# Transformer block with ReLU attention, layer norms and trigonometric feed-forward weights

A Trainium2 kernel in raw Bass, and a series of changes to it. Each change is traced through the code, then its result is given.

The kernel handles 2048 tokens of width 128 in four passes of 512 queries, each pass having 64 steps: 4 groups of 4 heads by 16 key tiles. In a step PE writes the four heads' scores into two of the three rotating PSUM pairs `sc`, ScalarE and VectorE apply ReLU into the four-slot ring `w_buf`, and PE accumulates the values into `pv` two steps later. Most of the projections, normalisations, residuals and feed-forward work runs as hooks placed between steps, each at a `(g, k)` position of an engine's own loop. Every engine has its own instruction stream. Counting semaphores such as `scores`, `relu` and `rep_ready` order the streams, and same-engine dependences are also waited for through semaphores such as `stats_own`.

## The inputs

The reference program's inputs, by name, type and shape:

~~~text
L0_attn_x: float32 [1, 2048, 128]
L0_attn_w_qkv: float32 [128, 384]
L0_attn_w_out: float32 [128, 128]
L0_attn_b_out: float32 [128]
L0_attn_gamma: float32 [128]
L0_attn_beta: float32 [128]
L0_ffn_theta: float32 [128, 128]
L0_ffn_phi: float32 [128, 128]
L0_ffn_theta_noise: float32 [128, 128]
L0_ffn_phi_noise: float32 [128, 128]
~~~

## The kernel

This version passes the check below. Parts that the changes do not touch are left out, as marked.

~~~python
import math
from contextlib import ExitStack
import concourse.bass as bass
from concourse import mybir
F32 = mybir.dt.float32
F32R = mybir.dt.float32r
ALU = mybir.AluOpType
ACT = mybir.ActivationFunctionType
P = 128
S, D, H = 2048, 128, 16
HD = D // H
NT = S // P
TPC = 4
NC = NT // TPC
CW = TPC * P
G = 4
HPG = H // G
VW = 32
STEPS = G * NT
W_STEPS = 4
WARM_UP = 7
PSUM_PAIRS = 3
LAG = 2
FIRST_BOTH_LATE = ((4, 11, 13, 15), (3, 8, 10, 12, 14), (3, 5, 8, 10), (5, 8, 11, 13))
DVE_BOTH_LATE = ((), (), (12,), (3,))
BOTH_LATE = ((3, 7, 11, 13, 15), (3, 5, 7, 9, 11, 15), (3, 7, 11, 15), (3, 7, 11, 15))
LN_EPS = 1e-5
DEN_EPS = 1e-6 * math.sqrt(HD)
TWO_PI = 2 * math.pi
ROUND = 1.5 * 2.0**23
TWO_PI_PARTS = (6.28125, 0.0019340515136718750, TWO_PI - 6.28125 - 0.0019340515136718750)
PI_BELOW = 3.1415925
NORM_SEQ = 2
POST_SEQ = 7
class Own:
    def __init__(self, engine, sem, base=0):
        self.engine, self.sem, self.base, self.n = engine, sem, base, 0
    def later(self, instruction):
        self.n += 1
        instruction.then_inc(self.sem, 1)
    def wait(self):
        self.engine.wait_ge(self.sem, self.base + self.n)
    def __call__(self, instruction):
        self.later(instruction)
        self.wait()
def block_kernel(nc, x, w_qkv, w_out, b_out, gamma, beta, theta, phi, theta_noise, phi_noise, out):
# ... lines 47 to 49 left out
    with ctx:
        def sb(name, shape, dt=F32):
            return ctx.enter_context(nc.sbuf_tensor(name, shape, dt))
        def sem(name):
            return ctx.enter_context(nc.semaphore(name))
# ... lines 55 to 82 left out
        pv_dram = nc.dram_tensor("pv_dram", [G, HPG, VW, CW], F32).ap()
        inverse_dram = nc.dram_tensor("inverse_dram", [H, CW], F32).ap()
# ... lines 85 to 110 left out
        eps_dram = nc.dram_tensor("eps_dram", [NT, P], F32).ap()
# ... lines 112 to 117 left out
        sc = [ctx.enter_context(nc.psum_tensor(f"sc{i}", [P, 2, CW], F32)) for i in range(PSUM_PAIRS)]
        pv = [ctx.enter_context(nc.psum_tensor(f"pv{i}", [P, CW], F32)) for i in range(2)]
# ... lines 120 to 216 left out
        def k_turn(c):
            return (4, 1, 2, 3)[c]
        def chunk(c):
            return bass.ds(c * TPC, TPC)
# ... lines 221 to 233 left out
            def sl(self):
                return slice(self.lo, self.lo + self.tiles)
            def cols(self):
                return slice(self.lo * P, (self.lo + self.tiles) * P)
            def all(self):
                return range(self.lo, self.lo + self.tiles)
            def rows(self):
                return bass.ds(self.j * TPC + self.lo, self.tiles)
            def pieces(self):
                if self.half is None:
                    return [(2 * self.j + i, range(2 * i, 2 * i + 2), pv[1]) for i in range(2)]
                return [(2 * (self.j + self.half) + i, range(self.lo + i, self.lo + i + 1), bank)
                        for i, bank in enumerate((self.o_bank, self.y_bank))]
        def pair_bank(c, s, late):
            return (2 * (STEPS * c + s) + late) % PSUM_PAIRS
        def act_takes_both(c, s):
            return s % NT in (BOTH_LATE if c else FIRST_BOTH_LATE)[s // NT]
        def dve_takes_both(c, s):
            return c == 0 and s % NT in DVE_BOTH_LATE[s // NT]
        def row(v, d):
            return v[:, :].unsqueeze(1).to_broadcast([P, d, D])
        with nc.Block() as block:
            @block.sync
            def _(sp):
                def replicate_q(c, g):
                    for j in range(4):
                        src = q_lo if j % 2 else q_hi
                        sp.dma_start(
                            q_rep[j:P:4, g, :].bitcast(F32),
                            src[32 * g:32 * g + 32, bass.ds(c * CW, CW)].bitcast(F32),
                        ).then_inc(q_loaded[g], 16)
# ... lines 265 to 271 left out
                def store(part):
                    sp.wait_ge(x2_ready, part.n + 1 if part.half is None else part.j + 2 * part.half + 2)
                    sp.dma_start(out_v[:, part.rows(), :], x2[:, part.sl(), :]).then_inc(stored, 16)
# ... lines 275 to 296 left out
                def next_queries(c, g):
                    if c == 0:
                        sp.wait_ge(q_lo_ready, c + 2)
                    for s in scores:
                        sp.wait_ge(s, STEPS * c + NT * (g + 1))
                    replicate_q(c + 1, g)
# ... lines 303 to 345 left out
            def _(pool):
# ... lines 347 to 354 left out
                def pad_v(g):
                    heads = slice(HPG * g, HPG * (g + 1))
                    nc.gpsimd.memset(v_sb[:, :, heads, HD + 1:VW], 0.0).then_inc(v_pad, 1)
                pad_v(0)
                def means(c):
                    return mv[:, chunk(c), 0:1].to_broadcast([P, TPC, D])
# ... lines 361 to 402 left out
                def mean_again(part):
                    pool.wait_ge(x1_ready, part.n + 1)
                    nc.gpsimd.tensor_tensor(x2[:, part.sl(), :], x1[:, part.sl(), :],
                                            mv[:, part.rows(), 0:1].to_broadcast([P, part.tiles, D]),
                                            ALU.add).then_inc(mean_back, 1)
# ... lines 408 to 417 left out
                def centred_tail():
# ... lines 419 to 428 left out
                    nc.gpsimd.tensor_tensor(x_tail[:, 0, :, :], xn[:, last, :], row(bias_tail, TPC),
                                            ALU.add).then_inc(x_tail_centred, 1)
                    pool.wait_ge(x_tail_centred, 1)
                    nc.gpsimd.tensor_tensor(x_tail[:, 1, :, :], x_tail[:, 0, :, :], row(gamma_b, TPC),
                                            ALU.mult).then_inc(tail_ready, 1)
                nc.gpsimd.memset(eps_col[:, :], LN_EPS).then_inc(eps_ready, 1)
                scale_o(0, G)
# ... lines 436 to 448 left out
            def _(act):
                def root(c):
                    act.wait_ge(var_ready, c + 1)
                    nc.scalar.activation(rstd[:, chunk(c)], inv_var[:, chunk(c)], ACT.Sqrt).then_inc(rstd_ready, 1)
                def take_xT(c):
                    act.wait_ge(xT_done, c + 2)
                    nc.scalar.copy(xT[:, c * CW:(c + 1) * CW], xT_bank[c]).then_inc(xT_ready, 1)
                def take_k(c):
                    act.wait_ge(k_done, k_turn(c))
                    nc.scalar.copy(k_hi[:, c * CW:(c + 1) * CW], k_bank[c]).then_inc(k_hi_ready, 1)
                def take_q(c):
                    act.wait_ge(q_done, c + 1)
                    nc.scalar.copy(q_hi[:, c * CW:(c + 1) * CW], q_bank[c]).then_inc(q_hi_ready, 1)
                def take_v(c):
                    act.wait_ge(v_done, c + 1)
                    act.wait_ge(var_ready, c + 1)
                    nc.scalar.activation(v_sb[:, chunk(c), :, HD],
                                         inv_var[:, chunk(c)].unsqueeze(2).to_broadcast([P, TPC, H]), ACT.Sqrt)
                    for t in range(TPC):
                        n = c * TPC + t
                        last = nc.scalar.activation(v_sb[:, n, :, 0:HD],
                                                    v_bank[c][:, t * P:(t + 1) * P].rearrange("p (h d) -> p h d", h=H),
                                                    ACT.Copy, scale=inv_var[:, n:n + 1])
                    last.then_inc(v_ready, 1)
                def take_head(head, bank, n, ready, cols):
                    act.wait_ge(rep_done, n + 1)
                    nc.scalar.copy(head[:, cols], bank[:, cols]).then_inc(ready, 1)
                act.dma_start(x_sb[:, 2:TPC, :], x_v[:, 2:TPC, :]).then_inc(x_second, 16)
                act.wait_ge(ident_ready, 1)
                nc.scalar.activation(spare_act[:, :], ident[:, 0:1], ACT.Sqrt)
                for half in range(2):
                    act.wait_ge(xT_done, half + 1)
                    cols = slice(half * 2 * P, (half + 1) * 2 * P)
                    nc.scalar.copy(xT[:, cols], xT_bank[0][:, half, 0:2 * P]).then_inc(xT_ready, 1)
                take_xT(1)
                take_head(q_head, pv[0][:, :], 0, q_head_ready, slice(0, CW))
                take_head(k_head, sc[2][:, 1, :], 1, k_head_ready, slice(0, CW))
                take_v(0)
                def relu_step(c, s):
                    early, late = sc[pair_bank(c, s, 0)], sc[pair_bank(c, s, 1)]
                    act.wait_ge(scores[0], STEPS * c + s + 1)
                    none = dve_takes_both(c, s)
                    nc.scalar.activation(w_buf[:, s % W_STEPS, 0, :], early[:, 0, :],
                                         ACT.Relu).then_inc(relu[0], 2 if none else 1)
                    if none:
                        return
                    act.wait_ge(scores[1], STEPS * c + s + 1)
                    n = 2 if act_takes_both(c, s) else 1
                    nc.scalar.activation(w_buf[:, s % W_STEPS, 2:2 + n, :], late[:, 0:n, :],
                                         ACT.Relu).then_inc(relu[0], 1)
                def take_pv(m, bank):
                    act.wait_ge(pv_done, m + 1)
                    act.wait_ge(pv_saved, 16 * m)
                    nc.scalar.copy(pv_sb[:, :], bank[:, :]).then_inc(pv_out, 1)
                def trig():
                    act.wait_ge(angles_ready, 1)
                    nc.scalar.activation(ffn_w[:, :, :], angles[:, 0:2, :], ACT.Sin).then_inc(trig_done, 1)
                def sine_table():
                    act.wait_ge(angles_ready, 1)
                    nc.scalar.activation(spare_act[:, :], angles[:, 0, 0:1], ACT.Sin)
                def sqrt_table():
                    nc.scalar.activation(spare_act[:, :], rstd[:, 0:1], ACT.Sqrt)
                def take_oT(part):
                    last = slice((G - 1) * HPG * HD, P)
                    act.wait_ge(oT_done, part.half + 1)
                    nc.scalar.copy(oT[last, part.cols()],
                                   part.o_bank[last, 0:part.tiles * P]).then_inc(oT_ready, 1)
                def post_root(part):
                    act.wait_ge(iv_ready[0], part.n + 1)
                    nc.scalar.activation(rs_p[:, part.sl()], iv_p[:, 0, part.sl()], ACT.Sqrt).then_inc(rs_ready, 1)
                def take_x1T(part):
                    act.wait_ge(x1T_done, part.n + 1)
                    nc.scalar.copy(x1T[:, part.cols()], part.x1_bank[:, 0:part.tiles * P]).then_inc(x1T_ready, 1)
                def square(part, i):
                    n, tiles, bank = part.pieces()[i]
                    act.wait_ge(ffn_done, n + 1)
                    nc.scalar.activation(sq[:, tiles.start:tiles.stop, :, :].rearrange("p t c d -> p (t c d)"),
                                         bank[:, 0:len(tiles) * 2 * D], ACT.Square).then_inc(sq_ready, 1)
                def magnitude(part, i):
                    n, tiles, _ = part.pieces()[i]
                    if i == 0:
                        act.wait_ge(iv_ready[1], part.n + 1)
                    act.wait_ge(sum_ready, n + 1)
                    for t in tiles:
                        last = nc.scalar.activation(mag[:, t, :], mag[:, t, :], ACT.Sqrt, scale=iv_p[:, 1, t:t + 1])
                    last.then_inc(mag_ready, 1)
                def after_pass(j):
                    part = Part(j)
                    return [((1, 4), lambda: post_root(part)), ((1, 13), lambda: take_x1T(part)),
                            ((2, 5), lambda: square(part, 0)), ((2, 9), lambda: square(part, 1)),
                            ((2, 13), lambda: magnitude(part, 0)), ((3, 5), lambda: magnitude(part, 1))]
                def run_pass(c, hooks):
                    for g in range(G):
                        for k in range(NT):
                            relu_step(c, NT * g + k)
                            if k == 1 and not c == g == 0:
                                take_pv(G * c + g - 1, pv[(g + 1) % 2])
                            for at, hook in hooks:
                                if at == (g, k):
                                    hook()
                run_pass(0, [((0, 0), lambda: take_k(1)), ((0, 1), lambda: take_xT(2)),
                             ((0, 2), lambda: take_v(1)), ((0, 3), lambda: take_k(2)), ((0, 4), lambda: take_xT(3)),
                             ((0, 5), lambda: take_k(3)), ((0, 6), lambda: take_k(0)), ((0, 7), lambda: take_q(0)),
                             ((0, 8), lambda: take_v(2)), ((0, 10), lambda: take_v(3)),
                             ((0, 12), lambda: root(0)), ((0, 12), lambda: root(1)),
                             ((0, 13), lambda: root(2)), ((0, 13), lambda: root(3)),
                             ((1, 8), lambda: take_q(1)), ((2, 8), lambda: take_q(2)),
                             ((3, 8), lambda: take_q(3)), ((2, 12), sine_table), ((2, 14), trig), ((3, 3), sqrt_table)])
                for c in range(1, NC):
                    run_pass(c, after_pass(c - 1))
                halves = [Part(NC - 1, 0), Part(NC - 1, 1)]
                act.wait_ge(pv_done, G * NC)
                act.wait_ge(pv_saved, 16 * (G * NC - 1))
                for part in halves:
                    nc.scalar.copy(pv_sb[:, part.cols()], pv[1][:, part.cols()]).then_inc(pv_out, 1)
                def tail_root(part):
                    act.wait_ge(tail_var, part.half + 1)
                    nc.scalar.activation(std_p[:, part.sl()], mv_p[:, part.sl(), 1], ACT.Sqrt,
                                         bias=eps_col[:, :]).then_inc(tail_std, 1)
                act.wait_ge(eps_ready, 1)
                for stage in (take_oT, tail_root, take_x1T):
                    for part in halves:
# ... lines 571 to 576 left out
            def _(dve):
# ... lines 578 to 585 left out
                rows(nc.vector.tensor_scalar_mul(low_rows[:, :], low_rows[:, :], -1.0))
                def statistics(c):
                    dve.wait_ge(x_loaded[c], 16)
                    for t in range(c * TPC, (c + 1) * TPC):
                        if t == 2:
                            dve.wait_ge(x_second, 16)
                        last = nc.vector.bn_stats(stats[:, t, :], x_sb[:, t, :])
                    last.then_inc(stats_own, 1)
                def variance(c):
                    dve.wait_ge(stats_own, c + 1)
                    for t in range(c * TPC, (c + 1) * TPC):
                        last = nc.vector.bn_aggr(mv[:, t, :], stats[:, t, :])
                    own(last)
                    own(nc.vector.tensor_scalar_add(var_eps[:, chunk(c)], mv[:, chunk(c), 1], LN_EPS))
                    nc.vector.reciprocal(inv_var[:, chunk(c)], var_eps[:, chunk(c)]).then_inc(var_ready, 1)
                def low_part(lo, hi, hi_ready, lo_ready, c, bank, turn):
                    cols = slice(c * CW, (c + 1) * CW)
                    dve.wait_ge(hi_ready, turn)
                    nc.vector.tensor_tensor(lo[:, cols], bank, hi[:, cols].bitcast(F32),
                                            ALU.subtract).then_inc(lo_ready, 1)
                def take_k(c):
                    low_part(k_lo, k_hi, k_hi_ready, k_lo_ready, c, k_bank[c], k_turn(c))
                def take_q(c):
                    low_part(q_lo, q_hi, q_hi_ready, q_lo_ready, c, q_bank[c], c + 1)
                def low_rows_of(out, head, bank, n, ready, cols):
                    dve.wait_ge(ready, 1)
                    nc.vector.scalar_tensor_tensor(out=out[:, cols], in0=head[:, cols].bitcast(F32),
                                                   scalar=low_rows[:, n:n + 1], in1=bank[:, cols], op0=ALU.mult, op1=ALU.add).then_inc(rep_ready, 1)
                def take_weights():
                    centred_w = sc[2][:, 1, 0:3 * D].rearrange("p (h c d) -> p c h d", h=H, c=3)
                    dve.wait_ge(w_centred, 1)
                    for n in range(2):
                        nc.vector.tensor_copy(w_rep[:, n, :].rearrange("p (h d j) -> p h d j", h=HPG, j=4),
                                              centred_w[:, n, 0:HPG].unsqueeze(3).to_broadcast([P, HPG, HD, 4])
                                              ).then_inc(w_rep_ready, 1)
                    nc.vector.tensor_copy(w3[:, :, :].rearrange("p c (h d) -> p c h d", h=H),
                                          centred_w).then_inc(w3_ready, 1)
                statistics(0)
                take_weights()
                statistics(1)
                variance(0)
                low_rows_of(q_rep[:, 0, :], q_head, pv[0][:, :], 0, q_head_ready, slice(0, CW))
                low_rows_of(k_rep[:, 0, 0:CW], k_head, sc[2][:, 1, :], 1, k_head_ready, slice(0, P))
                low_rows_of(k_rep[:, 0, 0:CW], k_head, sc[2][:, 1, :], 1, k_head_ready, slice(P, CW))
                def relu_step(c, s):
                    early, late = sc[pair_bank(c, s, 0)], sc[pair_bank(c, s, 1)]
                    both = act_takes_both(c, s)
                    dve.wait_ge(scores[0], STEPS * c + s + 1)
                    nc.vector.tensor_scalar(w_buf[:, s % W_STEPS, 1, :], early[:, 1, :],
                                            0.0, None, ALU.max).then_inc(relu[1], 2 if both else 1)
                    if not both:
                        dve.wait_ge(scores[1], STEPS * c + s + 1)
                        n = 0 if dve_takes_both(c, s) else 1
                        nc.vector.tensor_scalar(w_buf[:, s % W_STEPS, 2 + n:4, :], late[:, n:2, :],
                                                0.0, None, ALU.max).then_inc(relu[1], 1)
                def normalise(half, bank, tiles):
                    own = Own(dve, norm_own, NORM_SEQ * half)
                    n = tiles.stop - tiles.start
# ... lines 644 to 651 left out
                    nc.vector.tensor_tensor(
                        o_sb[:, tiles, (G - 1) * HPG * HD:].rearrange("p t (i d) -> p t i d", i=HPG),
                        pvT[:, :, :, 0:HD], den[:, tiles, :].unsqueeze(3).to_broadcast([P, n, HPG, HD]),
                        ALU.mult).then_inc(normed, 1)
                def invert_sums(c, groups):
                    rows = slice(0, HPG * HD * groups)
                    own = Own(dve, inverse_own, c)
                    dve.wait_ge(sums_loaded, 16 * (c + 1))
                    if c > 0:
                        dve.wait_ge(inverse_saved, 16 * c)
                    dve.wait_ge(eps_loaded, 16 * NC)
                    own(nc.vector.tensor_tensor(sums[rows, :], sums[rows, :], eps_spread[rows, c, :], ALU.add))
                    nc.vector.reciprocal(inverse[rows, :], sums[rows, :]).then_inc(inverse_ready, 1)
                def trig_angles(own):
                    both = angles[:, 0:2, :]
                    def add_noise():
                        dve.wait_ge(angles_loaded, 64)
                        own(nc.vector.tensor_tensor(both, both, angles[:, 2:4, :], ALU.add))
                    def in_turns():
                        nc.vector.tensor_scalar(turns[:, 0, :], angles[:, 0, :], 1 / TWO_PI, 0.25, ALU.mult, ALU.add)
                        own(nc.vector.tensor_scalar(turns[:, 1, :], angles[:, 1, :], 1 / TWO_PI, None, ALU.mult))
                    def whole_turns():
                        own(nc.vector.tensor_scalar_add(turns[:, :, :], turns[:, :, :], ROUND))
                        own(nc.vector.tensor_scalar_add(turns[:, :, :], turns[:, :, :], -ROUND))
                    def subtract(part):
                        own(nc.vector.scalar_tensor_tensor(out=both, in0=turns[:, :, :], scalar=-part, in1=both,
                                                           op0=ALU.mult, op1=ALU.add))
                    def clamp():
                        own(nc.vector.tensor_scalar_add(angles[:, 0, :], angles[:, 0, :], math.pi / 2))
                        nc.vector.tensor_scalar(both, both, PI_BELOW, -PI_BELOW, ALU.min,
                                                ALU.max).then_inc(angles_ready, 1)
                    return [add_noise, in_turns, whole_turns,
                            *(lambda part=part: subtract(part) for part in TWO_PI_PARTS), clamp]
                def residual(part):
                    dve.wait_ge(proj_done, part.n + 1)
                    nc.vector.tensor_tensor(
                        y[:, part.sl(), :],
                        part.y_bank[:, 0:part.tiles * P].rearrange("p (t d) -> p t d", t=part.tiles),
                        xn[:, part.rows(), :], ALU.add).then_inc(y_ready, 1)
                    dve.wait_ge(y_ready, part.n + 1)
                def post_stats(part, src):
                    for t in part.all():
                        last = nc.vector.bn_stats(stats_p[:, t, :], src[:, t, :])
                    part.chain(last)
                def post_inverse(part, norm):
                    nc.vector.memset(spare[:, :], 0.0)
                    for t in part.all():
                        last = nc.vector.bn_aggr(mv_p[:, t, :], stats_p[:, t, :])
                    part.chain(last)
                    part.chain(nc.vector.tensor_scalar_add(iv_p[:, norm, part.sl()], mv_p[:, part.sl(), 1], LN_EPS))
                    nc.vector.reciprocal(iv_p[:, norm, part.sl()],
                                         iv_p[:, norm, part.sl()]).then_inc(iv_ready[norm], 1)
                def times_gamma(part):
                    for t in part.all():
                        last = nc.vector.scalar_tensor_tensor(out=y[:, t, :], in0=y[:, t, :], scalar=mv_p[:, t, 0:1],
                                                              in1=gamma_b[:, :], op0=ALU.subtract, op1=ALU.mult)
                    part.chain.later(last)
                def first_residual(part):
                    dve.wait_ge(rs_ready, part.n + 1)
                    part.chain.wait()
                    for t in part.all():
                        last = nc.vector.scalar_tensor_tensor(
                            out=x1[:, t, :], in0=y[:, t, :], scalar=rs_p[:, t:t + 1],
                            in1=x_sb[:, bass.ds(part.j * TPC + t, 1), :].rearrange("p o d -> p (o d)"),
                            op0=ALU.mult, op1=ALU.add)
                    last.then_inc(x1_ready, 1)
                    dve.wait_ge(x1_ready, part.n + 1)
                def centre_ffn_w():
                    dve.wait_ge(means_done, 1)
                    nc.vector.tensor_copy(eps_T[:, :], pv[0][0:NT, 2 * D:2 * D + P]).then_inc(eps_T_ready, 1)
                    both = ffn_w[:, :, :].rearrange("p c d -> p (c d)")
                    nc.vector.tensor_tensor(both, both, pv[0][:, 0:2 * D], ALU.subtract).then_inc(ffn_w_ready, 1)
                def start_chain(part):
                    part.chain = Own(dve, *part.own)
                    return part
                def after_pass(j):
                    part = start_chain(Part(j))
                    return [((0, 7), lambda: invert_sums(j, G)),
                            ((0, 13), lambda: residual(part)), ((0, 15), lambda: post_stats(part, y)),
                            ((1, 3), lambda: post_inverse(part, 0)), ((1, 5), lambda: times_gamma(part)),
                            ((1, 7), lambda: first_residual(part)), ((1, 9), lambda: post_stats(part, x1)),
                            ((1, 11), lambda: post_inverse(part, 1)),
                            ((3, 15), lambda: dve.wait_ge(x2_ready, part.n + 1))]
                def run_pass(c, hooks):
                    for g in range(G):
                        for k in range(NT):
                            relu_step(c, NT * g + k)
                            for at, hook in hooks:
                                if at == (g, k):
                                    hook()
                trig = Own(dve, trig_own)
                run_pass(0, [((0, 0), lambda: take_k(1)), ((0, 1), lambda: variance(1)),
                             ((0, 2), lambda: statistics(2)), ((0, 4), lambda: variance(2)),
                             ((0, 8), lambda: statistics(3)), ((0, 9), lambda: variance(3)),
                             ((0, 3), lambda: take_k(2)), ((0, 5), lambda: take_k(3)),
                             ((0, 6), lambda: take_k(0)), ((0, 7), lambda: take_q(0)),
                             ((1, 8), lambda: take_q(1)), ((2, 8), lambda: take_q(2)),
                             ((3, 8), lambda: take_q(3)), ((3, 13), centre_ffn_w)]
                         + list(zip(((1, 10), (1, 12), (1, 14), (2, 3), (2, 5), (2, 7), (2, 10)),
                                    trig_angles(trig))))
                dve.wait_ge(xb_ready, 2 * NC - 1)
                dve.wait_ge(consts_loaded, 64)
                def tail_means():
                    own = Own(dve, means_own)
                    nc.vector.tensor_reduce(row_means[:, 0:1], wout_sb[:, :], mybir.AxisListType.X, ALU.add)
                    own(nc.vector.tensor_reduce(row_means[:, 1:2], bout_b[:, :], mybir.AxisListType.X, ALU.add))
                    nc.vector.tensor_scalar_mul(row_means[:, :], row_means[:, :], 1 / D).then_inc(means_ready, 1)
                for c in range(1, NC):
# ... lines 760 to 763 left out
                def tail_stats(part):
                    dve.wait_ge(proj_done, part.n + 1)
                    for n, t in enumerate(part.all()):
                        last = nc.vector.bn_stats(stats_p[:, t, :], part.y_bank[:, n * P:(n + 1) * P])
                    own[part.half](last)
                def tail_variance(part):
                    for t in part.all():
                        last = nc.vector.bn_aggr(mv_p[:, t, :], stats_p[:, t, :])
                    last.then_inc(tail_var, 1)
                def tail_inverse(part):
                    dve.wait_ge(tail_std, part.half + 1)
                    own[part.half].later(nc.vector.reciprocal(rs_p[:, part.sl()], std_p[:, part.sl()]))
                def tail_x1(part):
                    dve.wait_ge(scaled_done, part.half + 1)
                    own[part.half].wait()
                    for n, t in enumerate(part.all()):
                        last = nc.vector.scalar_tensor_tensor(
                            out=x1[:, t, :], in0=pv[part.half][:, n * P:(n + 1) * P], scalar=rs_p[:, t:t + 1],
                            in1=x_sb[:, bass.ds(part.j * TPC + t, 1), :].rearrange("p o d -> p (o d)"),
                            op0=ALU.mult, op1=ALU.add)
                    last.then_inc(x1_ready, 1)
                    dve.wait_ge(x1_ready, part.n + 1)
                def tail_sum(part, i):
                    n, (t,), _ = part.pieces()[i]
                    dve.wait_ge(sq_ready, n + 1)
                    nc.vector.tensor_tensor(mag[:, t, :], sq[:, t, 0, :], sq[:, t, 1, :],
                                            ALU.add).then_inc(sum_ready, 1)
                def tail_finish(part, i):
                    n, (t,), _ = part.pieces()[i]
                    if i == 0:
                        dve.wait_ge(mean_back, part.n + 1)
                    dve.wait_ge(mag_ready, n + 1)
                    nc.vector.tensor_tensor(x2[:, t, :], x2[:, t, :], mag[:, t, :], ALU.add).then_inc(x2_ready, 1)
                for part in halves:
                    normalise(part.half, part.pv_bank, part.sl())
# ... lines 799 to 816 left out
            def _(pe):
                def transpose_first():
                    for t in range(TPC):
                        if t % 2 == 0:
                            pe.wait_ge(x_second if t else x_loaded[0], 16)
                        last = nc.tensor.transpose(xT_bank[0][:, t // 2, t % 2 * P:(t % 2 + 1) * P], x_sb[:, t, :], ident[:, :])
                        if t % 2:
                            last.then_inc(xT_done, 1)
                def project_rep(n, bank):
                    pe.wait_ge(w_rep_ready, n + 1)
                    nc.tensor.matmul(bank, w_rep[:, n, :], xT[:, 0:CW], start=True,
                                     stop=True).then_inc(rep_done, 1)
                def transpose_x(c):
                    pe.wait_ge(x_loaded[c], 16)
                    if c == 2:
                        pe.wait_ge(xT_ready, 3)
                    elif c == 3:
                        pe.wait_ge(k_hi_ready, k_turn(2))
                        pe.wait_ge(k_lo_ready, k_turn(2))
                    for t in range(TPC):
                        last = nc.tensor.transpose(xT_bank[c][:, t * P:(t + 1) * P], x_sb[:, c * TPC + t, :],
                                                   ident[:, :])
                    last.then_inc(xT_done, 1)
                def project_k(c):
# ... lines 841 to 846 left out
                    nc.tensor.matmul(k_bank[c], w3[:, 1, :], xT[:, c * CW:(c + 1) * CW], start=True,
                                     stop=True).then_inc(k_done, 1)
                def project_q(c):
                    if c > 0:
# ... lines 851 to 854 left out
                    nc.tensor.matmul(q_bank[c], w3[:, 0, :], xT[:, c * CW:(c + 1) * CW], start=True,
                                     stop=True).then_inc(q_done, 1)
                def project_v(c):
                    if c == 1:
                        pe.wait_ge(xT_ready, 4)
                    elif c == 2:
                        pe.wait_ge(q_hi_ready, 1)
                        pe.wait_ge(q_lo_ready, 1)
                    elif c == 3:
                        pe.wait_ge(v_ready, 3)
                    for t in range(TPC):
                        last = nc.tensor.matmul(v_bank[c][:, t * P:(t + 1) * P],
                                                xT[:, (c * TPC + t) * P:(c * TPC + t + 1) * P], w3[:, 2, :],
                                                start=True, stop=True)
                    last.then_inc(v_done, 1)
                def warm_up(n, bank):
                    for _ in range(n):
                        nc.tensor.matmul(bank[:, 0:P], ident[:, :], ident[:, :], start=True, stop=True)
# ... lines 873 to 875 left out
                pe.wait_ge(centring_ready, 1)
                pe.wait_ge(wqkv_loaded, 16)
                nc.tensor.matmul(sc[2][:, 1, 0:3 * D], x1T[:, 0:P], wqkv_sb[:, :], start=True,
                                 stop=True).then_inc(w_centred, 1)
                transpose_x(1)
                pe.wait_ge(xT_ready, 2)
                project_rep(0, pv[0][:, :])
                pe.wait_ge(w3_ready, 1)
                project_rep(1, sc[2][:, 1, :])
                pe.wait_ge(w3_ready, 1)
                project_v(0)
                def score_step(c, s):
                    g, k = divmod(s, NT)
                    first = c == 0
                    if k == 0:
                        if first and g == 0:
                            pe.wait_ge(rep_ready, 2)
                        else:
                            pe.wait_ge(q_loaded[g], 64 * (c + 1) - (64 if g == 0 else 0))
                    if first and g == 0 and k == 1:
                        pe.wait_ge(rep_ready, 3)
                    if first and g == 0 and k % TPC == 0 and k > 0:
                        pe.wait_ge(k0_loaded[k // TPC], 64)
                    if first and g > 0 and k == 0:
                        pe.wait_ge(k_loaded[g], 64)
                    for half in range(2):
                        buf = pair_bank(c, s, half)
                        pair = 2 * (STEPS * c + s) + half
                        if pair >= PSUM_PAIRS:
                            for r in relu:
                                pe.wait_ge(r, pair - PSUM_PAIRS + 1)
                        elif buf == 0:
                            pe.wait_ge(xT_ready, 2)
                        elif buf == 2:
                            pe.wait_ge(rep_ready, 3)
                            pe.wait_ge(v_ready, 1)
                        for i in (2 * half, 2 * half + 1):
                            rows = slice(32 * i, 32 * i + 32)
                            last = nc.tensor.matmul(sc[buf][:, i % 2, :], k_rep[rows, g, k * P:(k + 1) * P],
                                                    q_rep[rows, g, :], start=True, stop=True)
                        last.then_inc(scores[half], 1)
                def value_step(c, s):
                    g, k = divmod(s, NT)
                    first = c == 0
                    bank = pv[g % 2]
                    for r in relu:
                        pe.wait_ge(r, 2 * (STEPS * c + s) + 2)
                    if k == 0:
                        if first:
                            pe.wait_ge(v_pad, g + 1)
                        if not first or g >= 2:
                            pe.wait_ge(pv_out, G * c + g - 1)
                        if first and g == 1:
                            pe.wait_ge(v_ready, NC)
                        if first and g >= 2:
                            pe.wait_ge(q_lo_ready, g)
# ... lines 932 to 947 left out
                    if k == NT - 1:
                        last.then_inc(pv_done, 1)
                def transpose_tiles(bank, src, tiles, done):
                    for n, t in enumerate(tiles):
                        last = nc.tensor.transpose(bank[:, n * P:(n + 1) * P], src(t), ident[:, :])
                    last.then_inc(done, 1)
                def transpose_pv(half, bank, tiles):
                    pe.wait_ge(pv_out, G * NC + half)
                    transpose_tiles(bank, lambda t: pv_sb[:, t * P:(t + 1) * P], tiles, pvT_done)
                def transpose_o(part):
                    pe.wait_ge(o_zero, 1)
                    pe.wait_ge(normed, part.half + 1)
                    transpose_tiles(part.o_bank, lambda t: o_sb[:, t, :], part.all(), oT_done)
# ... lines 961 to 970 left out
                def transpose_x1(part):
                    pe.wait_ge(x1_ready, part.n + 1)
                    if part.half is None:
                        pe.wait_ge(pv_out, G * part.j + G + 1)
                    transpose_tiles(part.x1_bank, lambda t: x1[:, t, :], part.all(), x1T_done)
                def ffn_means():
                    pe.wait_ge(averager_ready, 1)
                    pe.wait_ge(trig_done, 1)
                    pe.wait_ge(q_hi_ready, NC)
                    pe.wait_ge(q_lo_ready, NC)
                    nc.tensor.matmul(pv[0][:, 0:2 * D], averager[:, :], ffn_w[:, :, :].rearrange("p c d -> p (c d)"),
                                     start=True, stop=True)
                    pe.wait_ge(eps_std_ready, 1)
                    nc.tensor.transpose(pv[0][0:NT, 2 * D:2 * D + P], eps_std[:, :],
                                        ident[:, :]).then_inc(means_done, 1)
                def ffn(part, i):
                    n, tiles, bank = part.pieces()[i]
                    if i == 0:
                        pe.wait_ge(x1T_ready, part.n + 1)
                        if part.half is None:
                            pe.wait_ge(pv_out, G * part.j + G + 2)
                    elif part.half is None:
                        pe.wait_ge(sq_ready, n)
                    for m, t in enumerate(tiles):
                        last = nc.tensor.matmul(bank[:, m * 2 * D:(m + 1) * 2 * D], x1T[:, t * P:(t + 1) * P],
                                                ffn_w[:, :, :].rearrange("p c d -> p (c d)"), start=True, stop=True)
                    last.then_inc(ffn_done, 1)
                def after_pass(j):
                    part = Part(j)
                    return [((0, 12), lambda: project_out(part)),
                            ((1, 11), lambda: transpose_x1(part)), ((2, 4), lambda: ffn(part, 0)),
                            ((2, 8), lambda: ffn(part, 1))]
                def run_pass(c, hooks):
                    for s in range(STEPS):
                        score_step(c, s)
                        if s < LAG and c > 0:
                            value_step(c - 1, STEPS - LAG + s)
                        if s == 0:
                            if c == 0:
                                project_k(1)
                            continue
                        g, k = divmod(s - 1, NT)
                        for at, hook in hooks:
                            if at == (g, k):
                                hook()
                        if s >= LAG:
                            value_step(c, s - LAG)
                run_pass(0, [((0, 0), lambda: transpose_x(2)), ((0, 1), lambda: project_v(1)),
# ... lines 1019 to 1022 left out
                         + [((c, 7), lambda c=c: project_q(c)) for c in range(1, NC)] + [((3, 11), ffn_means)])
                pe.wait_ge(consts_loaded, 64)
                pe.wait_ge(ffn_w_ready, 1)
                for c in range(1, NC):
# ... lines 1027 to 1031 left out
                def tail_x(part, which, bank):
                    nc.tensor.matmul(bank[:, 0:part.tiles * P], ident[:, :],
                                     x_tail[:, which, part.sl(), :].rearrange("p t d -> p (t d)"),
                                     start=True, stop=False)
# ... lines 1036 to 1061 left out
_INS = ["x", "w_qkv", "w_out", "b_out", "gamma", "beta", "theta", "phi", "theta_noise", "phi_noise"]
def kernel(**inputs):
# ... lines 1064 to 1068 left out
    for name in _INS:
# ... lines 1070 to 1072 left out
        args.append(nc.dram_tensor(f"{name}_dram", a.shape, mybir.dt.from_np(a.dtype), kind="ExternalInput").ap())
    args.append(nc.dram_tensor("out_dram", (1, S, D), F32, kind="ExternalOutput").ap())
# ... lines 1075 to 1078 left out
~~~

## The check

Each version is built for the chip and then run in the instruction-level simulator with its race detector on. The run must end, and the outputs must be finite and agree with the reference within bounds. A version can fail by a data race (a PSUM bank conflict among them), a semaphore race, a deadlock, NaN or inf, wrong values, a read of memory that it has not written, or a refusal by the build. The simulator fills memory that was never written with NaN and refuses most reads of bytes that still belong to an earlier tile.

## Change 1, to the kernel above

This one passes the check and is taken as given; a later change starts from it.

~~~diff
--- before.py
+++ after.py
@@ -607,8 +607,8 @@
                     low_part(k_lo, k_hi, k_hi_ready, k_lo_ready, c, k_bank[c], k_turn(c))
                 def take_q(c):
                     low_part(q_lo, q_hi, q_hi_ready, q_lo_ready, c, q_bank[c], c + 1)
-                def low_rows_of(out, head, bank, n, ready, cols):
-                    dve.wait_ge(ready, 1)
+                def low_rows_of(out, head, bank, n, ready, cols, turn=1):
+                    dve.wait_ge(ready, turn)
                     nc.vector.scalar_tensor_tensor(out=out[:, cols], in0=head[:, cols].bitcast(F32),
                                                    scalar=low_rows[:, n:n + 1], in1=bank[:, cols], op0=ALU.mult, op1=ALU.add).then_inc(rep_ready, 1)
                 def take_weights():
~~~

## Change 2, to the kernel above

~~~diff
--- before.py
+++ after.py
@@ -18,7 +18,7 @@
 VW = 32
 STEPS = G * NT
 W_STEPS = 4
-WARM_UP = 7
+WARM_UP = 9
 PSUM_PAIRS = 3
 LAG = 2
 FIRST_BOTH_LATE = ((4, 11, 13, 15), (3, 8, 10, 12, 14), (3, 5, 8, 10), (5, 8, 11, 13))
@@ -470,9 +470,9 @@
                                                     v_bank[c][:, t * P:(t + 1) * P].rearrange("p (h d) -> p h d", h=H),
                                                     ACT.Copy, scale=inv_var[:, n:n + 1])
                     last.then_inc(v_ready, 1)
-                def take_head(head, bank, n, ready, cols):
+                def take_head(head, bank, n, ready):
                     act.wait_ge(rep_done, n + 1)
-                    nc.scalar.copy(head[:, cols], bank[:, cols]).then_inc(ready, 1)
+                    nc.scalar.copy(head[:, :], bank).then_inc(ready, 1)
                 act.dma_start(x_sb[:, 2:TPC, :], x_v[:, 2:TPC, :]).then_inc(x_second, 16)
                 act.wait_ge(ident_ready, 1)
                 nc.scalar.activation(spare_act[:, :], ident[:, 0:1], ACT.Sqrt)
@@ -481,8 +481,8 @@
                     cols = slice(half * 2 * P, (half + 1) * 2 * P)
                     nc.scalar.copy(xT[:, cols], xT_bank[0][:, half, 0:2 * P]).then_inc(xT_ready, 1)
                 take_xT(1)
-                take_head(q_head, pv[0][:, :], 0, q_head_ready, slice(0, CW))
-                take_head(k_head, sc[2][:, 1, :], 1, k_head_ready, slice(0, CW))
+                take_head(k_head, sc[1][:, 0, :], 0, k_head_ready)
+                take_head(q_head, pv[0][:, :], 1, q_head_ready)
                 take_v(0)
                 def relu_step(c, s):
                     early, late = sc[pair_bank(c, s, 0)], sc[pair_bank(c, s, 1)]
@@ -607,14 +607,14 @@
                     low_part(k_lo, k_hi, k_hi_ready, k_lo_ready, c, k_bank[c], k_turn(c))
                 def take_q(c):
                     low_part(q_lo, q_hi, q_hi_ready, q_lo_ready, c, q_bank[c], c + 1)
-                def low_rows_of(out, head, bank, n, ready, cols):
+                def low_rows_of(out, head, bank, n, ready):
                     dve.wait_ge(ready, 1)
-                    nc.vector.scalar_tensor_tensor(out=out[:, cols], in0=head[:, cols].bitcast(F32),
-                                                   scalar=low_rows[:, n:n + 1], in1=bank[:, cols], op0=ALU.mult, op1=ALU.add).then_inc(rep_ready, 1)
+                    nc.vector.scalar_tensor_tensor(out=out, in0=head[:, :].bitcast(F32), scalar=low_rows[:, n:n + 1],
+                                                   in1=bank, op0=ALU.mult, op1=ALU.add).then_inc(rep_ready, 1)
                 def take_weights():
                     centred_w = sc[2][:, 1, 0:3 * D].rearrange("p (h c d) -> p c h d", h=H, c=3)
                     dve.wait_ge(w_centred, 1)
-                    for n in range(2):
+                    for n in (1, 0):
                         nc.vector.tensor_copy(w_rep[:, n, :].rearrange("p (h d j) -> p h d j", h=HPG, j=4),
                                               centred_w[:, n, 0:HPG].unsqueeze(3).to_broadcast([P, HPG, HD, 4])
                                               ).then_inc(w_rep_ready, 1)
@@ -624,9 +624,9 @@
                 take_weights()
                 statistics(1)
                 variance(0)
-                low_rows_of(q_rep[:, 0, :], q_head, pv[0][:, :], 0, q_head_ready, slice(0, CW))
-                low_rows_of(k_rep[:, 0, 0:CW], k_head, sc[2][:, 1, :], 1, k_head_ready, slice(0, P))
-                low_rows_of(k_rep[:, 0, 0:CW], k_head, sc[2][:, 1, :], 1, k_head_ready, slice(P, CW))
+                low_rows_of(k_rep[:, 0, 0:CW], k_head, sc[1][:, 0, :], 1, k_head_ready)
+                low_rows_of(q_rep[:, 0, :], q_head, pv[0][:, :], 0, q_head_ready)
+                variance(1)
                 def relu_step(c, s):
                     early, late = sc[pair_bank(c, s, 0)], sc[pair_bank(c, s, 1)]
                     both = act_takes_both(c, s)
@@ -740,9 +740,9 @@
                                 if at == (g, k):
                                     hook()
                 trig = Own(dve, trig_own)
-                run_pass(0, [((0, 0), lambda: take_k(1)), ((0, 1), lambda: variance(1)),
-                             ((0, 2), lambda: statistics(2)), ((0, 4), lambda: variance(2)),
-                             ((0, 8), lambda: statistics(3)), ((0, 9), lambda: variance(3)),
+                run_pass(0, [((0, 0), lambda: take_k(1)), ((0, 1), lambda: statistics(2)),
+                             ((0, 2), lambda: variance(2)), ((0, 4), lambda: statistics(3)),
+                             ((0, 8), lambda: variance(3)),
                              ((0, 3), lambda: take_k(2)), ((0, 5), lambda: take_k(3)),
                              ((0, 6), lambda: take_k(0)), ((0, 7), lambda: take_q(0)),
                              ((1, 8), lambda: take_q(1)), ((2, 8), lambda: take_q(2)),
@@ -823,7 +823,7 @@
                         if t % 2:
                             last.then_inc(xT_done, 1)
                 def project_rep(n, bank):
-                    pe.wait_ge(w_rep_ready, n + 1)
+                    pe.wait_ge(w_rep_ready, 2 - n)
                     nc.tensor.matmul(bank, w_rep[:, n, :], xT[:, 0:CW], start=True,
                                      stop=True).then_inc(rep_done, 1)
                 def transpose_x(c):
@@ -879,9 +879,8 @@
                                  stop=True).then_inc(w_centred, 1)
                 transpose_x(1)
                 pe.wait_ge(xT_ready, 2)
+                project_rep(1, sc[1][:, 0, :])
                 project_rep(0, pv[0][:, :])
-                pe.wait_ge(w3_ready, 1)
-                project_rep(1, sc[2][:, 1, :])
                 pe.wait_ge(w3_ready, 1)
                 project_v(0)
                 def score_step(c, s):
@@ -892,8 +891,6 @@
                             pe.wait_ge(rep_ready, 2)
                         else:
                             pe.wait_ge(q_loaded[g], 64 * (c + 1) - (64 if g == 0 else 0))
-                    if first and g == 0 and k == 1:
-                        pe.wait_ge(rep_ready, 3)
                     if first and g == 0 and k % TPC == 0 and k > 0:
                         pe.wait_ge(k0_loaded[k // TPC], 64)
                     if first and g > 0 and k == 0:
@@ -906,8 +903,9 @@
                                 pe.wait_ge(r, pair - PSUM_PAIRS + 1)
                         elif buf == 0:
                             pe.wait_ge(xT_ready, 2)
-                        elif buf == 2:
-                            pe.wait_ge(rep_ready, 3)
+                        elif buf == 1:
+                            pe.wait_ge(rep_ready, 1)
+                        else:
                             pe.wait_ge(v_ready, 1)
                         for i in (2 * half, 2 * half + 1):
                             rows = slice(32 * i, 32 * i + 32)
~~~

The change projects the replicated keys first, into `sc[1][:, 0, :]`, merges their low-row operations, moves the DVE's statistics and variances, and sets `WARM_UP` to 9. Two things are to be checked: whether `sc[1][:, 0, :]` is free from `project_rep`'s write until its last reader finishes, and whether every wait on `w_rep_ready`, `rep_done` and `rep_ready` matches the new order and number of increments.

`project_rep(1, sc[1][:, 0, :])` writes the bank and raises `rep_done` to 1. ScalarE's `take_head` on `k_head` reads it behind `rep_done` at 1, and the first `low_rows_of` reads it behind `k_head_ready` at 1, so the two readers take turns. Between that projection and the scores PE issues only `project_rep(0, pv[0][:, :])` and `project_v(0)`, whose reader `take_v(0)` is awaited through `v_ready` where scores write `sc[2]`. Pair 1 of step 0 next writes `sc[1]`, behind `pe.wait_ge(rep_ready, 2)`. Both reads are over by then.

`take_weights` loops over `(1, 0)`, so `w_rep_ready` is 1 for the key weights and 2 for the query weights; `2 - n` asks for exactly these. The Trainium skill ("TensorE: Matmul & The Clock Gate") has matmuls complete in program order, so `rep_done` at 1 means keys and at 2 queries, as the `take_head` calls expect. `rep_ready` gets two increments, all 512 key columns and then the queries; the wait for 2 covers both operands, and `score_step` no longer asks for 3. The statistics still run 0, 1, 2, 3, matching `stats_own` at `c + 1`.

Verdict: it passes the check.

Result: the version passed the check.

## Change 3, on top of change 1

~~~diff
--- before.py
+++ after.py
@@ -482,7 +482,8 @@
                     nc.scalar.copy(xT[:, cols], xT_bank[0][:, half, 0:2 * P]).then_inc(xT_ready, 1)
                 take_xT(1)
                 take_head(q_head, pv[0][:, :], 0, q_head_ready, slice(0, CW))
-                take_head(k_head, sc[2][:, 1, :], 1, k_head_ready, slice(0, CW))
+                take_head(k_head, sc[2][:, 1, :], 1, k_head_ready, slice(0, P))
+                take_head(k_head, sc[2][:, 1, :], 1, k_head_ready, slice(P, CW))
                 take_v(0)
                 def relu_step(c, s):
                     early, late = sc[pair_bank(c, s, 0)], sc[pair_bank(c, s, 1)]
@@ -626,7 +627,7 @@
                 variance(0)
                 low_rows_of(q_rep[:, 0, :], q_head, pv[0][:, :], 0, q_head_ready, slice(0, CW))
                 low_rows_of(k_rep[:, 0, 0:CW], k_head, sc[2][:, 1, :], 1, k_head_ready, slice(0, P))
-                low_rows_of(k_rep[:, 0, 0:CW], k_head, sc[2][:, 1, :], 1, k_head_ready, slice(P, CW))
+                low_rows_of(k_rep[:, 0, 0:CW], k_head, sc[2][:, 1, :], 1, k_head_ready, slice(P, CW), 2)
                 def relu_step(c, s):
                     early, late = sc[pair_bank(c, s, 0)], sc[pair_bank(c, s, 1)]
                     both = act_takes_both(c, s)
~~~

The change splits ScalarE's copy into `k_head` into two column ranges, and makes the last `low_rows_of` call wait for `k_head_ready` at 2. Two things are to be checked: whether each `low_rows_of` call on `k_head` waits for the copy that writes its columns, and whether ScalarE's and VectorE's accesses to the bank of `sc[2][:, 1, :]` are ordered as that bank requires.

ScalarE's first `take_head` on `k_head` writes columns 0 to 127 and raises `k_head_ready` to 1; the second writes columns 128 to 511 and raises it to 2. `low_rows_of` with `slice(0, P)` waits for 1, and the call with `slice(P, CW)` waits for 2. Each call reads `k_head` columns that are already written.

`sc[2][:, 1, :]` holds 512 float32 values per partition, 2048 bytes, which is one PSUM bank. The second `take_head` waits only for `rep_done` at 2, already reached, so ScalarE goes on to read columns 128 to 511 of that bank. The same `k_head_ready` at 1 releases VectorE, whose `in1=bank[:, cols]` reads columns 0 to 127 on all 128 partitions. No semaphore stands between these two reads. The Trainium skill ("PSUM — Partial Sum Buffer") says that two engines on one bank and quadrant collide, reads against reads and disjoint columns included, and that colliding readers mostly get wrong data. The accesses to the bank are unordered.

Verdict: it fails with a data race.

Result: the version failed with a data race.

~~~text
PsumBankConflict: PSUM bank conflict (core 0): DVE READ(sc2) and the earlier Activation READ(sc2) both use PSUM bank 5, partitions 0-31, and nothing orders them: the earlier instruction is Activation instruction #8 and engine DVE is only synchronized with Activation instructions through #7. Two engines may not access one 2048-byte PSUM bank within the same 32-partition quadrant at the same time, reads included and whether or not their bytes overlap (here partitions 0-127 on Activation and 0-127 on DVE): the bank is one single-ported RAM per partition and the hardware does not arbitrate. On trn2 the NEFF runs to completion and NRT reports TRAINIUM_NC_ERROR_TYPE_PSUM_COLLISION (NRT_EXEC_COMPLETED_WITH_ERR, code 1004), a colliding read can return corrupted data and a colliding Activation or DVE write is mostly dropped; measured for every pairing of a PE write, an Activation read or write and a DVE read or write in one block, clean across quadrants and across banks. Order the two with a semaphore wait, or put them on different banks. (neuron-cc's scheduler fences such pairs, in a pass concourse does not run; Tile serializes the accesses to each PSUM bank.)
[cut]
~~~

## Change 4, to the kernel above

~~~diff
--- before.py
+++ after.py
@@ -18,12 +18,12 @@
 VW = 32
 STEPS = G * NT
 W_STEPS = 4
-WARM_UP = 7
+WARM_UP = 6
 PSUM_PAIRS = 3
 LAG = 2
-FIRST_BOTH_LATE = ((4, 11, 13, 15), (3, 8, 10, 12, 14), (3, 5, 8, 10), (5, 8, 11, 13))
-DVE_BOTH_LATE = ((), (), (12,), (3,))
-BOTH_LATE = ((3, 7, 11, 13, 15), (3, 5, 7, 9, 11, 15), (3, 7, 11, 15), (3, 7, 11, 15))
+FIRST_BOTH_LATE = ((4, 11, 13, 15), (3, 8, 10, 12, 14), (3, 5, 10, 12), (5, 8, 13))
+DVE_BOTH_LATE = ((), (), (7,), (11,))
+BOTH_LATE = ((3, 7, 11, 13, 15), (3, 5, 6, 8, 9, 11, 15), (3, 7, 11, 15), (3, 7, 11, 15))
 LN_EPS = 1e-5
 DEN_EPS = 1e-6 * math.sqrt(HD)
 TWO_PI = 2 * math.pi
@@ -504,8 +504,7 @@
                     act.wait_ge(angles_ready, 1)
                     nc.scalar.activation(ffn_w[:, :, :], angles[:, 0:2, :], ACT.Sin).then_inc(trig_done, 1)
                 def sine_table():
-                    act.wait_ge(angles_ready, 1)
-                    nc.scalar.activation(spare_act[:, :], angles[:, 0, 0:1], ACT.Sin)
+                    nc.scalar.activation(spare_act[:, :], ident[:, 0:1], ACT.Sin)
                 def sqrt_table():
                     nc.scalar.activation(spare_act[:, :], rstd[:, 0:1], ACT.Sqrt)
                 def take_oT(part):
@@ -553,7 +552,7 @@
                              ((0, 12), lambda: root(0)), ((0, 12), lambda: root(1)),
                              ((0, 13), lambda: root(2)), ((0, 13), lambda: root(3)),
                              ((1, 8), lambda: take_q(1)), ((2, 8), lambda: take_q(2)),
-                             ((3, 8), lambda: take_q(3)), ((2, 12), sine_table), ((2, 14), trig), ((3, 3), sqrt_table)])
+                             ((3, 8), lambda: take_q(3)), ((2, 7), sine_table), ((2, 14), trig), ((3, 11), sqrt_table)])
                 for c in range(1, NC):
                     run_pass(c, after_pass(c - 1))
                 halves = [Part(NC - 1, 0), Part(NC - 1, 1)]
@@ -683,6 +682,9 @@
                     return [add_noise, in_turns, whole_turns,
                             *(lambda part=part: subtract(part) for part in TWO_PI_PARTS), clamp]
                 def residual(part):
+                    if part.j == 0:
+                        dve.wait_ge(consts_loaded, 64)
+                        dve.wait_ge(xb_ready, 2 * NC - 1)
                     dve.wait_ge(proj_done, part.n + 1)
                     nc.vector.tensor_tensor(
                         y[:, part.sl(), :],
@@ -701,21 +703,23 @@
                     part.chain(nc.vector.tensor_scalar_add(iv_p[:, norm, part.sl()], mv_p[:, part.sl(), 1], LN_EPS))
                     nc.vector.reciprocal(iv_p[:, norm, part.sl()],
                                          iv_p[:, norm, part.sl()]).then_inc(iv_ready[norm], 1)
-                def times_gamma(part):
-                    for t in part.all():
+                def times_gamma(part, piece):
+                    for t in part.all()[2 * piece:2 * piece + 2]:
                         last = nc.vector.scalar_tensor_tensor(out=y[:, t, :], in0=y[:, t, :], scalar=mv_p[:, t, 0:1],
                                                               in1=gamma_b[:, :], op0=ALU.subtract, op1=ALU.mult)
-                    part.chain.later(last)
-                def first_residual(part):
+                    if piece == 1:
+                        part.chain.later(last)
+                def first_residual(part, piece):
                     dve.wait_ge(rs_ready, part.n + 1)
                     part.chain.wait()
-                    for t in part.all():
+                    for t in part.all()[2 * piece:2 * piece + 2]:
                         last = nc.vector.scalar_tensor_tensor(
                             out=x1[:, t, :], in0=y[:, t, :], scalar=rs_p[:, t:t + 1],
                             in1=x_sb[:, bass.ds(part.j * TPC + t, 1), :].rearrange("p o d -> p (o d)"),
                             op0=ALU.mult, op1=ALU.add)
-                    last.then_inc(x1_ready, 1)
-                    dve.wait_ge(x1_ready, part.n + 1)
+                    if piece == 1:
+                        last.then_inc(x1_ready, 1)
+                        dve.wait_ge(x1_ready, part.n + 1)
                 def centre_ffn_w():
                     dve.wait_ge(means_done, 1)
                     nc.vector.tensor_copy(eps_T[:, :], pv[0][0:NT, 2 * D:2 * D + P]).then_inc(eps_T_ready, 1)
@@ -728,9 +732,10 @@
                     part = start_chain(Part(j))
                     return [((0, 7), lambda: invert_sums(j, G)),
                             ((0, 13), lambda: residual(part)), ((0, 15), lambda: post_stats(part, y)),
-                            ((1, 3), lambda: post_inverse(part, 0)), ((1, 5), lambda: times_gamma(part)),
-                            ((1, 7), lambda: first_residual(part)), ((1, 9), lambda: post_stats(part, x1)),
-                            ((1, 11), lambda: post_inverse(part, 1)),
+                            ((1, 3), lambda: post_inverse(part, 0)), ((1, 5), lambda: times_gamma(part, 0)),
+                            ((1, 6), lambda: times_gamma(part, 1)), ((1, 8), lambda: first_residual(part, 0)),
+                            ((1, 9), lambda: first_residual(part, 1)), ((1, 11), lambda: post_stats(part, x1)),
+                            ((1, 15), lambda: post_inverse(part, 1)),
                             ((3, 15), lambda: dve.wait_ge(x2_ready, part.n + 1))]
                 def run_pass(c, hooks):
                     for g in range(G):
@@ -740,17 +745,15 @@
                                 if at == (g, k):
                                     hook()
                 trig = Own(dve, trig_own)
-                run_pass(0, [((0, 0), lambda: take_k(1)), ((0, 1), lambda: variance(1)),
+                run_pass(0, [((0, 0), lambda: statistics(1)), ((0, 0), lambda: take_k(1)), ((0, 1), lambda: variance(1)),
                              ((0, 2), lambda: statistics(2)), ((0, 4), lambda: variance(2)),
                              ((0, 8), lambda: statistics(3)), ((0, 9), lambda: variance(3)),
                              ((0, 3), lambda: take_k(2)), ((0, 5), lambda: take_k(3)),
                              ((0, 6), lambda: take_k(0)), ((0, 7), lambda: take_q(0)),
                              ((1, 8), lambda: take_q(1)), ((2, 8), lambda: take_q(2)),
                              ((3, 8), lambda: take_q(3)), ((3, 13), centre_ffn_w)]
-                         + list(zip(((1, 10), (1, 12), (1, 14), (2, 3), (2, 5), (2, 7), (2, 10)),
+                         + list(zip(((1, 10), (1, 12), (1, 14), (2, 3), (2, 5), (2, 10), (2, 12)),
                                     trig_angles(trig))))
-                dve.wait_ge(xb_ready, 2 * NC - 1)
-                dve.wait_ge(consts_loaded, 64)
                 def tail_means():
                     own = Own(dve, means_own)
                     nc.vector.tensor_reduce(row_means[:, 0:1], wout_sb[:, :], mybir.AxisListType.X, ALU.add)
~~~

The change retunes the ReLU split and `WARM_UP`, moves table loads and hooks, splits `times_gamma` and `first_residual`, moves two DVE waits into `residual`, and adds a `statistics(1)` hook. Two things are to be checked: whether the moved `consts_loaded` and `xb_ready` waits precede every DVE read they guard, and whether each `variance(c)` wait on `stats_own` covers all writes of the `stats` it reads.

The waits for `consts_loaded` at 64 and `xb_ready` at 7 now stand at the head of `residual` for `part.j == 0`, hook `(0, 13)` of pass 1. Among the printed hooks, `gamma_b` is read by `times_gamma` from `(1, 5)` and the `x_sb` residual by `first_residual` from `(1, 8)`. Both follow on the same queue.

`statistics(1)` still stands after `take_weights()`, and hook `(0, 0)` calls it again. `stats_own` is 2 before the loop; the second call rewrites `stats[:, 4:8, :]` and raises it to 3. `variance(1)` at `(0, 1)` waits for 2, already true, so its `bn_aggr` reads the rewritten tiles with no semaphore covering the rewrite. That is the race. The Trainium skill ("VectorE: DVE Perf Modes") measured that one intervening DVE operation removes the stale read; `take_k(1)` and `relu_step` intervene, so the stale read measured there may not show here, but the check still requires the order to be given by a wait or an explicit drain.

A second fault has the same root: `variance(2)` waits for 3 and `variance(3)` for 4, each reached one statistics call early. They stand at `(0, 4)` and `(0, 9)`, so `variance(1)` is met first.

Verdict: it fails with a data race.

Result: the version failed with a data race.

~~~text
RaceCondition: Single-core race (core 0)
READ(stats) without proper synchronization with prior op WRITE(stats) which is DVE instruction #27, but this READ is only synchronized with DVE instructions through #25.
Prior Instruction I-1654 : DVE BNStats wait:S[x_loaded1]>=16 out=[dt.float32@stats_set+24:[[96, 128], [1, 6]]] in=[dt.float32@x_sb_set+512:[[2048, 128], [1, 128]]] 
Current Instruction I-1665 : DVE BNStatsAggregate wait:S[stats_own]>=2 out=[dt.float32@mv_set+8:[[32, 128], [1, 2]]] in=[dt.float32@stats_set+24:[[96, 128], [1, 6]]] 
~~~
